# A change to a kernel

A Trainium2 kernel in Tile for eight cores. Each change is traced through the code before it is run; then its result is given, and at the end why.

## The inputs

From the reference program:

~~~python
kernel_name = 'mk_seq_postln_d2_jaxref_r8_0e98e3'
~~~

The reference program's inputs, by name, type and shape, before any split over the cores:

~~~text
L0_attn_x: bfloat16 [8, 256, 256]
L0_attn_w_qkv: bfloat16 [256, 768]
L0_attn_w_out: bfloat16 [256, 256]
L0_attn_ln_scale: bfloat16 [16]
L0_attn_ln_bias: bfloat16 [16]
L0_ffn_w_gate: bfloat16 [1024, 256]
L0_ffn_w_up: bfloat16 [1024, 256]
L0_ffn_w_down: bfloat16 [256, 1024]
L1_attn_wq: bfloat16 [256, 256]
L1_attn_wk: bfloat16 [256, 256]
L1_attn_wv: bfloat16 [256, 256]
L1_attn_wo: bfloat16 [256, 256]
L1_attn_rel_pos: bfloat16 [127, 8]
L1_ffn_router_w: bfloat16 [8, 256]
L1_ffn_w_gate: bfloat16 [8, 256, 176]
L1_ffn_w_up: bfloat16 [8, 256, 176]
L1_ffn_w_down: bfloat16 [8, 176, 256]
L1_ffn_sw_gate: bfloat16 [256, 704]
L1_ffn_sw_up: bfloat16 [256, 704]
L1_ffn_sw_down: bfloat16 [704, 256]
L1_ffn_shared_gate_w: bfloat16 [256]
~~~

## The kernel

This version passes the check below.

~~~python
from contextlib import ExitStack
import ml_dtypes
import numpy as np
import concourse.bass as bass
from concourse import mybir
from concourse.kernels.custom_comms.mesh import tile_mesh_allgather_device
_CORES = ("core_a", "core_b", "hbm")
BF = mybir.dt.bfloat16
F32 = mybir.dt.float32
ACT = mybir.ActivationFunctionType
ALU = mybir.AluOpType
AX = mybir.AxisListType
EPS = 1e-5
LIFT = 70.0
FLOOR = 1e-26
PHASE1 = """
p P 6 p P p 2 p P 1 P 6 p P T a p P a A A 3 a A a A a A a a a 6 A A 6 f D A A f A A A f T T f f f F F F q q 4 F F F q R 8 Q 3 Q 3 Q
"""
PHASE2 = """
a a a a a a a a A a A a A a A a A a A m A n A m A A n m n A A A n m n M m N n M m N N n M N n n
"""
PHASE3 = """
M N M N M N N N
"""
def input_shard_spec():
    return {"L0_attn_x": (_CORES, None, None)}
class _Table:
    def __init__(self):
        self.parts, self.off, self.pos = [], {}, 0
    def add(self, name, arr):
        arr = np.asarray(arr, np.float32)
        full = np.zeros((128, arr.shape[1]), np.float32)
        full[: arr.shape[0]] = arr
        self.parts.append(full)
        self.off[name] = (self.pos, arr.shape[0], arr.shape[1])
        self.pos += arr.shape[1]
    def data(self):
        return np.concatenate(self.parts, 1).astype(ml_dtypes.bfloat16)
def _tables():
    p = np.arange(128)
    d = p % 16
    early, late = _Table(), _Table()
    inv = 1.0 / 10000.0 ** (np.arange(0, 16, 2, dtype=np.float32) / 16)
    ang = np.arange(256, dtype=np.float32)[None, :] * inv[d % 8][:, None]
    early.add("cos", np.cos(ang))
    early.add("sin", np.where(d < 8, 1.0, -1.0)[:, None] * np.sin(ang))
    blk = (p[:, None] // 16 == p[None, :] // 16) / 16.0
    cen = np.eye(128) - blk
    early.add("center", cen)
    early.add("centerp", cen[np.where(d < 8, p + 8, p - 8)])
    early.add("mean", blk)
    early.add("ident", np.eye(128))
    early.add("ident2", 2 * np.eye(128))
    early.add("rep16", np.arange(16)[:, None] == d[None, :])
    early.add("mask2", np.stack([(p % 32) // 16 == v for v in range(2)], 1))
    early.add("mask4", np.stack([(p % 64) // 8 == v for v in range(4)], 1))
    early.add("sign", np.where(p % 64 < 32, 1.0, -1.0)[:, None])
    bound = np.stack([(p % 64 >= 32) & ((p % 32) // 8 == v) for v in range(4)], 1)
    early.add("bound", bound * -1.0 / np.sqrt(8.0) * (1 + 2.0**-7))
    sel = np.zeros((9, 256))
    sel[:8, :128] = np.arange(8)[:, None] == p[None, :] // 16
    sel[8, 128:] = 1
    late.add("sel", 0.5 * sel)
    src = np.clip(318 - np.arange(512), 0, 126)
    late.add("toep", np.arange(127)[:, None] == src[None, :])
    return early, late
def kernel(tc, ins, outs):
    nc = tc.nc
    pe, act, dve, pool = nc.tensor, nc.scalar, nc.vector, nc.gpsimd
    early, late = _tables()
    etab = nc.inline_tensor(early.data(), name="etab")
    ltab = nc.inline_tensor(late.data(), name="ltab")
    with ExitStack() as es:
        W = es.enter_context(tc.tile_pool(name="w", bufs=1))
        S = es.enter_context(tc.tile_pool(name="s", bufs=2))
        R2 = es.enter_context(tc.tile_pool(name="r2", bufs=3))
        R4 = es.enter_context(tc.tile_pool(name="r4", bufs=8))
        PC = es.enter_context(tc.tile_pool(name="pc", bufs=2, space=bass.MemoryType.PSUM))
        phase = es.enter_context(ExitStack())
        pools = {}
        def open_pools(**bufs):
            phase.close()
            for tag, n in bufs.items():
                pools[tag] = phase.enter_context(tc.tile_pool(name="p" + tag, bufs=n, space=bass.MemoryType.PSUM))
        def pa(name, dt=F32, n=1024):
            return pools["a"].tile([128, n], dt, name=name, tag="a")
        def pb(name, dt=F32, n=512):
            return pools["b"].tile([128, n], dt, name=name, tag="b")
        def pc_(name, dt=F32, n=512):
            return PC.tile([128, n], dt, name=name, tag="c")
        open_pools(z=1, b=5)
        pwz = pools["z"].tile([128, 512], F32, name="pwz")
        wz = W.tile([128, 512], BF, name="wz")
        wz1 = W.tile([128, 1], BF, name="wz1")
        dve.memset(wz1[:], 1.0)
        dve.memset(wz[:], 0.0)
        for i in range(8):
            pe.matmul(pwz[:], lhsT=wz[:, 0:128], rhs=wz[:], start=True, stop=True)
        wqkv = W.tile([128, 2, 768], BF, name="wqkv")
        wqs = ins["L0_attn_w_qkv"].rearrange("(k p) e -> p k e", p=128)
        act.dma_start(out=wqkv[:, :, 0:512], in_=wqs[:, :, 0:512])
        xT = W.tile([128, 2, 256], BF, name="xT")
        nc.sync.dma_start_transpose(out=xT[:], in_=ins["L0_attn_x"][0, :, :])
        ct = W.tile([128, early.pos], BF, name="ct")
        nc.sync.dma_start(out=ct[:], in_=etab[:, :])
        act.dma_start(out=wqkv[:, :, 512:768], in_=wqs[:, :, 512:768])
        lnv = W.tile([16, 2], BF, name="lnv")
        act.dma_start(out=lnv[:, 0:1], in_=ins["L0_attn_ln_scale"].rearrange("(p o) -> p o", o=1))
        act.dma_start(out=lnv[:, 1:2], in_=ins["L0_attn_ln_bias"].rearrange("(p o) -> p o", o=1))
        relp = W.tile([127, 8], BF, name="relp")
        act.dma_start(out=relp[:], in_=ins["L1_attn_rel_pos"][:, :])
        lt = W.tile([128, late.pos], BF, name="lt")
        act.dma_start(out=lt[:], in_=ltab[:, :])
        act.preload_act_table_set("natural_log_exp_and_others")
        x = W.tile([128, 2, 256], BF, name="x")
        nc.sync.dma_start(out=x[:], in_=ins["L0_attn_x"].rearrange("o (t p) e -> p (o t) e", p=128))
        wout = W.tile([128, 2, 256], BF, name="wout")
        nc.sync.dma_start(out=wout[:], in_=ins["L0_attn_w_out"].rearrange("(k p) e -> p k e", p=128))
        wgT = W.tile([128, 2, 1024], BF, name="wgT")
        wuT = W.tile([128, 2, 1024], BF, name="wuT")
        wdT = W.tile([128, 8, 256], BF, name="wdT")
        waT = W.tile([128, 4, 2, 256], BF, name="waT")
        for sn, dst in (("L0_ffn_w_gate", wgT), ("L0_ffn_w_up", wuT), ("L0_ffn_w_down", wdT)):
            nc.sync.dma_start_transpose(out=dst[:], in_=ins[sn][:, :])
        for i, n in enumerate(("wq", "wk", "wv", "wo")):
            nc.sync.dma_start_transpose(out=waT[:, i, :, :], in_=ins["L1_attn_" + n][:, :])
        rsg = W.tile([9, 256], BF, name="rsg")
        nc.sync.dma_start(out=rsg[0:8, :], in_=ins["L1_ffn_router_w"][:, :])
        nc.sync.dma_start(out=rsg[8:9, :], in_=ins["L1_ffn_shared_gate_w"].rearrange("(o d) -> o d", o=1))
        wg1 = W.tile([128, 2, 2112], BF, name="wg1")
        wu1 = W.tile([128, 2, 2112], BF, name="wu1")
        for t, en, sn in ((wg1, "L1_ffn_w_gate", "L1_ffn_sw_gate"), (wu1, "L1_ffn_w_up", "L1_ffn_sw_up")):
            for k in range(2):
                nc.sync.dma_start(
                    out=t[:, k, 0:1408].rearrange("p (e i) -> p e i", e=8),
                    in_=ins[en][:, k * 128 : (k + 1) * 128, :].rearrange("e p i -> p e i"),
                )
            nc.sync.dma_start(out=t[:, :, 1408:2112], in_=ins[sn].rearrange("(k p) i -> p k i", p=128))
        wd1 = W.tile([128, 17, 256], BF, name="wd1")
        nc.sync.dma_start(
            out=wd1[:, 0:11, :],
            in_=ins["L1_ffn_w_down"].rearrange("e i h -> (e i) h").rearrange("(p c) h -> p c h", p=128),
        )
        nc.sync.dma_start(out=wd1[:, 11:16, :], in_=ins["L1_ffn_sw_down"][0:640, :].rearrange("(c p) h -> p c h", p=128))
        nc.sync.dma_start(out=wd1[0:64, 16, :], in_=ins["L1_ffn_sw_down"][640:704, :])
        def cst(name, a=0, b=None):
            tab, til = (early, ct) if name in early.off else (late, lt)
            o, rows, cols = tab.off[name]
            return til[0:rows, o + a : o + (cols if b is None else b)]
        ident = cst("ident")
        epsb = W.tile([128, 1], F32, name="epsb")
        dve.memset(epsb[:], EPS)
        lift = W.tile([128, 1], F32, name="lift")
        dve.memset(lift[:], LIFT)
        mhalf = W.tile([128, 1], F32, name="mhalf")
        dve.memset(mhalf[:], -0.5)
        va0 = W.tile([128, 2, 16, 17], BF, name="va0")
        pool.memset(va0[:], 1.0)
        va1 = W.tile([128, 2, 32, 9], BF, name="va1")
        pool.memset(va1[:], 1.0)
        one = W.tile([128, 128], F32, name="one")
        pool.memset(one[:], 1.0)
        msk = W.tile([128, 11], F32, name="msk")
        dve.tensor_copy(msk[:, 0:2], cst("mask2"))
        dve.tensor_scalar(msk[:, 2:6], cst("mask4"), float(1.0 / np.sqrt(8.0)), None, ALU.mult)
        dve.tensor_copy(msk[:, 6:10], cst("bound"))
        dve.tensor_copy(msk[:, 10:11], cst("sign"))
        def feat(src, dst, eng):
            ps = pb("ft", BF, 1024)
            for k in range(2):
                pe.transpose(ps[:, k * 128 : (k + 1) * 128], src[:, k * 128 : (k + 1) * 128], ident)
            v = ps[:, 0:256].rearrange("p (k t) -> p k t", k=2)
            if eng is act:
                act.copy(dst, v)
            else:
                eng.tensor_copy(dst, v)
        def ln_stats(src, eps=EPS):
            st = R2.tile([128, 6], F32, name="st")
            mv = R2.tile([128, 2], F32, name="mv")
            dve.bn_stats(st[:], src)
            dve.bn_aggr(mv[:], st[:])
            ve = R2.tile([128, 1], F32, name="ve")
            dve.tensor_scalar(ve[:], mv[:, 1:2], eps, None, ALU.add)
            rs = R2.tile([128, 1], F32, name="rs")
            pool.tensor_tensor(rs[:], ve[:], mhalf[:], ALU.pow)
            return mv, rs
        def ln_apply(src, stats, name):
            mv, rs = stats
            hi = S.tile([128, 256], BF, name=name)
            dve.tensor_scalar(hi[:], src, mv[:, 0:1], rs[:], ALU.subtract, ALU.mult)
            return hi
        def ln_rest(src, stats, hi, name):
            low = S.tile([128, 256], BF, name=name)
            dve.scalar_tensor_tensor(low[:], src, stats[1][:], hi[:], ALU.mult, ALU.subtract)
            return low
        def spin(n):
            for _ in range(n):
                pe.matmul(pwz[:, 0:256], lhsT=wz[:, 0:128], rhs=wz[:, 0:256], start=True, stop=True)
        def residual(ps, parts, lhs=None):
            for i, r in enumerate(parts):
                pe.matmul(ps, lhsT=ident if lhs is None else lhs, rhs=r, start=i == 0, stop=False, skip_group_check=True)
        x1s, x2s, x3s = {}, {}, {}
        lnc = W.tile([128, 2], F32, name="lnc")
        qn = W.tile([128, 2, 256], BF, name="qn")
        km = W.tile([128, 2, 2, 256], BF, name="km")
        ropes = []
        def l0_project(t):
            tq = slice(t * 128, (t + 1) * 128)
            pp = pb("pp")
            for g in range(4):
                for k in range(2):
                    pe.matmul(pp[:, g * 128 : (g + 1) * 128], lhsT=wqkv[:, k, g * 128 : (g + 1) * 128], rhs=xT[:, k, tq], start=k == 0, stop=k == 1)
            ppv = pp[:].rearrange("p (g t) -> p g t", g=4)
            yield
            if t == 1:
                pln = pb("pln")
                pe.matmul(pln[:, 0:2], lhsT=cst("rep16"), rhs=lnv[:, :], start=True, stop=True)
                dve.tensor_copy(lnc[:], pln[:, 0:2])
            ra = R2.tile([128, 4, 128], BF, name="ra")
            rb = R2.tile([128, 4, 128], BF, name="rb")
            dve.tensor_tensor(ra[:], ppv, cst("cos")[:, tq].unsqueeze(1).broadcast_to([128, 4, 128]), ALU.mult)
            ropes.append(dve.tensor_tensor(rb[:], ppv, cst("sin")[:, tq].unsqueeze(1).broadcast_to([128, 4, 128]), ALU.mult))
            yield
            pc = pc_("pc")
            pe.matmul(pc[:], lhsT=cst("center"), rhs=ra[:].rearrange("p a b -> p (a b)"), start=True, stop=False)
            pe.matmul(pc[:], lhsT=cst("centerp"), rhs=rb[:].rearrange("p a b -> p (a b)"), start=False, stop=True)
            sq = R2.tile([128, 512], BF, name="sq")
            act.square(sq[:], pc[:])
            yield
            pvv = pb("pvv")
            pe.matmul(pvv[:], lhsT=cst("mean"), rhs=sq[:], start=True, stop=True)
            rstd = R2.tile([128, 512], F32, name="rstd")
            act.activation(rstd[:], pvv[:], ACT.Ln, bias=epsb[:])
            act.activation(rstd[:], rstd[:], ACT.Exp, scale=-0.5)
            yield
            tn = R2.tile([128, 512], F32, name="tn")
            dve.scalar_tensor_tensor(tn[:], pc[:], lnc[:, 0:1], rstd[:], ALU.mult, ALU.mult)
            act.activation(qn[:, :, tq], tn[:, 0:256].rearrange("p (a b) -> p a b", a=2), ACT.Identity, bias=lnc[:, 1:2])
            for v in range(2):
                dve.tensor_scalar(km[:, :, v, tq], tn[:, 256:512].rearrange("p (a b) -> p a b", a=2), lnc[:, 1:2], msk[:, v : v + 1], ALU.add, ALU.mult)
            yield
            pv = pb("pv")
            for k in range(2):
                pe.matmul(pv[:, 0:256], lhsT=xT[:, k, tq], rhs=wqkv[:, k, 512:768], start=k == 0, stop=k == 1)
            act.copy(va0[:, t, :, 0:16], pv[:, 0:256].rearrange("p (h d) -> p h d", d=16))
            yield
        masks = [None]
        def l0_attention(t):
            av = pc_("av")
            nk = t + 1
            hp = 4 // nk
            todo = []
            def scores(g0, X):
                tiles = [pb("sc0_%d" % i) for i in range(2)]
                heads = [[], []]
                for hh in range(hp):
                    g, v = (hh // 2, hh % 2) if t == 0 else (g0, hh)
                    for kc in range(nk):
                        for i in range(2):
                            r = 2 * X + i
                            rows = slice(32 * r, 32 * r + 32)
                            o = (hh * nk + kc) * 128
                            pe.matmul(
                                tiles[i][:, o : o + 128], lhsT=km[rows, g, v, kc * 128 : (kc + 1) * 128],
                                rhs=qn[rows, g, t * 128 : (t + 1) * 128], start=True, stop=True,
                            )
                            heads[i].append((g * 8 + 2 * r + v, kc, o))
                for i in range(2):
                    s2 = R4.tile([128, 512], F32, name="s2")
                    act.square(s2[:], tiles[i][:])
                    s4 = R4.tile([128, 512], BF, name="s4")
                    if t == 1 and i == 1 and X == 1:
                        act.square(s4[:], s2[:])
                    else:
                        dve.tensor_tensor(s4[:], s2[:], s2[:], ALU.mult)
                    s4v = s4[:].rearrange("p (n k c) -> p n k c", k=nk, c=128)[:, :, nk - 1, :]
                    masks[0] = pool.affine_select(s4v, s4v, [[0, 4 // nk], [1, 128]], ALU.is_ge, 0.0, base=0, channel_multiplier=-1)
                    todo.append((s4, heads[i]))
            def sums():
                for _ in range(2):
                    s4, heads = todo.pop(0)
                    for h, kc, o in sorted(heads):
                        pe.matmul(av[:, h * 17 : (h + 1) * 17], lhsT=s4[:, o : o + 128], rhs=va0[:, kc, h, :], start=kc == 0, stop=kc == nk - 1)
            pairs = [(g0, X) for g0 in range(nk) for X in range(2)]
            for i, p in enumerate(pairs):
                scores(*p)
                yield
            while todo:
                sums()
                yield
            avv = av[:, 0:272].rearrange("p (h d) -> p h d", d=17)
            rec = R2.tile([128, 16], F32, name="rec")
            dve.reciprocal(rec[:], avv[:, :, 16])
            at = R2.tile([128, 256], BF, name="at")
            dve.tensor_tensor(
                at[:].rearrange("p (h d) -> p h d", d=16), avv[:, :, 0:16], rec[:].unsqueeze(2).broadcast_to([128, 16, 16]), ALU.mult
            )
            yield
            atT = S.tile([128, 2, 128], BF, name="atT")
            feat(at, atT[:], act)
            po = pb("po")
            residual(po[:, 0:256], [x[:, t, :]])
            for k in range(2):
                pe.matmul(po[:, 0:256], lhsT=atT[:, k, :], rhs=wout[:, k, :], start=False, stop=k == 1, skip_group_check=True)
            yield
            st = ln_stats(po[:, 0:256])
            yield
            hi = ln_apply(po[:, 0:256], st, "x1")
            x1s[t] = hi, ln_rest(po[:, 0:256], st, hi, "x1l")
            yield
        rT = W.tile([128, 2, 9], BF, name="rT")
        def router_weights():
            prt = pb("prt", BF, 1024)
            for k in range(2):
                pe.transpose(prt[:, k * 16 : k * 16 + 9], rsg[:, k * 128 : (k + 1) * 128], ident[0:9, 0:9])
            dve.tensor_copy(rT[:], prt[:, 0:32].rearrange("p (k n) -> p k n", k=2)[:, :, 0:9])
            yield
        ebias = W.tile([128, 2, 256], BF, name="ebias")
        fhl = W.tile([127, 2, 128], BF, name="fhl")
        inrange = W.tile([128, 1], F32, name="inrange")
        def bias_table():
            fcol = W.tile([127, 1], F32, name="fcol")
            with tc.issue_after(ropes[1].ins):
                dve.reduce_sum(fcol[:], relp[:], axis=AX.X)
            ff = W.tile([127, 128], F32, name="ff")
            dve.tensor_scalar(ff[:], one[0:127, :], fcol[:], 0.125, ALU.mult, ALU.mult)
            dve.tensor_copy(fhl[:, 0, :], ff[:])
            dve.tensor_tensor(fhl[:, 1, :], ff[:], fhl[:, 0, :], ALU.subtract)
            yield
            pt = pb("pt")
            for i in range(2):
                pe.matmul(pt[:], lhsT=fhl[:, i, :], rhs=cst("toep"), start=i == 0, stop=i == 1)
            yield
            nfmax = W.tile([128, 1], F32, name="nfmax")
            dve.tensor_reduce(nfmax[:], pt[:, 191:320], AX.X, ALU.max, negate=True)
            low = W.tile([128, 1], F32, name="low")
            dve.tensor_reduce(low[:], pt[:, 191:320], AX.X, ALU.min)
            pool.tensor_tensor(low[:], low[:], nfmax[:], ALU.add)
            pool.tensor_scalar(inrange[:], low[:], -80.0, None, ALU.is_ge)
            skew = W.tile([128, 512], BF, name="skew")
            act.activation(skew[:], pt[:], ACT.Exp, bias=nfmax[:])
            skd = nc.dram_tensor("skew_dram", [129 * 512], BF, kind="Internal")
            nc.sync.dma_start(out=skd[0 : 128 * 512].rearrange("(p c) -> p c", c=512), in_=skew[:])
            for kc in range(2):
                st = 255 - kc * 128
                nc.sync.dma_start(
                    out=ebias[:, kc, :], in_=skd[st : st + 511 * 128].rearrange("(p c) -> p c", c=511)[:, 0:256]
                )
            yield
        def gated(weights, xt, chunks, P, out, pg, pu):
            for ps, w in ((pg, weights[0]), (pu, weights[1])):
                for i, c in enumerate(chunks):
                    for k in range(2):
                        pe.matmul(ps[0:P, i * 128 : (i + 1) * 128], lhsT=w[:, k, c], rhs=xt[:, k, :], start=k == 0, stop=k == 1)
            m = len(chunks) * 128
            th = R2.tile([128, 512], BF, name="th")
            act.activation(th[0:P, 0:m], pg[0:P, 0:m], ACT.Tanh, scale=0.5)
            w = R2.tile([128, 512], BF, name="gw")
            dve.scalar_tensor_tensor(w[0:P, 0:m], th[0:P, 0:m], 1.0, pg[0:P, 0:m], ALU.add, ALU.mult)
            dve.tensor_tensor(out, w[0:P, 0:m], pu[0:P, 0:m], ALU.mult)
        def l0_ffn(t):
            x1, x1l = x1s[t]
            x1T = S.tile([128, 2, 128], BF, name="x1T")
            feat(x1, x1T[:], act)
            py = pc_("py")
            residual(py[:, 0:256], [x1[:], x1l[:]], cst("ident2"))
            h0 = S.tile([128, 8, 128], BF, name="h0")
            yield
            for c in range(0, 8, 4):
                pg, pu = pb("pg"), pb("pu")
                gated((wgT, wuT), x1T, [slice(i * 128, (i + 1) * 128) for i in range(c, c + 4)], 128, h0[:, c : c + 4, :].rearrange("p a b -> p (a b)"), pg, pu)
                yield
            for c in range(8):
                pe.matmul(py[:, 0:256], lhsT=h0[:, c, :], rhs=wdT[:, c, :], start=False, stop=c == 7, skip_group_check=True)
            yield
            st = ln_stats(py[:, 0:256], 4 * EPS)
            yield
            hi = ln_apply(py[:, 0:256], st, "x2")
            x2s[t] = hi, ln_rest(py[:, 0:256], st, hi, "x2l")
            yield
        qa = W.tile([128, 4, 256], BF, name="qa")
        kb = W.tile([128, 4, 256], BF, name="kb")
        km1 = W.tile([128, 4, 4, 256], BF, name="km1")
        kab = W.tile([128, 2, 4], F32, name="kab")
        kq = W.tile([128, 4], F32, name="kq")
        waD = W.tile([128, 2, 2, 512], BF, name="waD")
        def twice():
            for w in range(2):
                for k in range(2):
                    with tc.issue_after(masks[0].ins):
                        pool.tensor_copy(
                            waD[:, w, k, :].rearrange("p (a d b) -> p a d b", a=8, d=2),
                            waT[:, w, k, :].rearrange("p (a b) -> p a b", a=8).unsqueeze(2).broadcast_to([128, 8, 2, 32]),
                        )
            yield
        def l1_project(t):
            tq = slice(t * 128, (t + 1) * 128)
            x2T = S.tile([128, 2, 128], BF, name="x2T")
            feat(x2s[t][0], x2T[:], act)
            yield
            ps = []
            for w in (1, 0):
                ps.append(pb("pkq%d" % w))
                for G in range(4):
                    for k in range(2):
                        pe.matmul(ps[-1][:, G * 128 : (G + 1) * 128], lhsT=waD[:, w, k, G * 128 : (G + 1) * 128], rhs=x2T[:, k, :], start=k == 0, stop=k == 1)
            pkv, pqv = [p[:].rearrange("p (g q) -> p g q", g=4) for p in ps]
            act.copy(kb[:, :, tq], pkv)
            dve.tensor_reduce(kab[:, t, :], pkv, AX.X, ALU.max, apply_absolute_value=True)
            qf = R2.tile([128, 4, 128], BF, name="qf")
            act.copy(qf[:], pqv)
            if t:
                dve.tensor_tensor(kab[:, 0, :], kab[:, 0, :], kab[:, 1, :], ALU.max)
                for a in (32, 96):
                    dve.tensor_copy(kq[a : a + 32, :], kab[a : a + 32, 0, :])
            else:
                dve.tensor_copy(kq[:], one[:, 0:4])
            yield
            pv1 = pb("pv1")
            for k in range(2):
                pe.matmul(pv1[:, 0:256], lhsT=x2T[:, k, :], rhs=waT[:, 2, k, :], start=k == 0, stop=k == 1)
            act.copy(va1[:, t, :, 0:8], pv1[:, 0:256].rearrange("p (h d) -> p h d", d=8))
            def keys(j):
                eng = dve if j < 2 else pool
                eng.tensor_scalar(km1[:, j, :, tq], kb[:, :, tq], msk[:, 2 + j : 3 + j], msk[:, 6 + j : 7 + j], ALU.mult, ALU.add)
            def queries(a, b):
                dve.scalar_tensor_tensor(qa[:, a:b, tq], qf[:, a:b, :], msk[:, 10:11], qf[:, a:b, :], ALU.mult, ALU.max)
                if t:
                    for j in range(a, b):
                        dve.tensor_scalar(qa[:, j, :], qa[:, j, :], kq[:, j : j + 1], None, ALU.mult)
            keys(0)
            queries(0, 1)
            keys(1)
            keys(2)
            keys(3)
            queries(1, 4)
            yield
        def l1_attention(t):
            x2, x2l = x2s[t]
            tq = slice(t * 128, (t + 1) * 128)
            av = pc_("av1")
            todo = []
            def scores(G, jp):
                ps = pa("sc1")
                heads = []
                for hh in range(2):
                    j = 2 * jp + hh
                    for kc in range(2):
                        for i in range(2):
                            rows = slice(64 * i, 64 * i + 64)
                            o = i * 512 + hh * 256
                            if kc == 0:
                                heads.append((8 * G + 4 * i + j, o))
                            pe.matmul(
                                ps[:, o + kc * 128 : o + (kc + 1) * 128], lhsT=km1[rows, j, G, kc * 128 : (kc + 1) * 128],
                                rhs=qa[rows, G, tq], start=True, stop=True,
                            )
                e = R4.tile([128, 1024], BF, name="e")
                act.activation(e[:], ps[:], ACT.Exp, bias=lift[:])
                ev = e[:].rearrange("p (n k q) -> p n k q", n=4, k=2)
                dve.tensor_tensor(ev, ev, ebias[:, :, tq].unsqueeze(1).broadcast_to([128, 4, 2, 128]), ALU.mult)
                todo.append((e, heads))
            def sums():
                e, heads = todo.pop(0)
                for h, o in heads:
                    for kc in range(2):
                        pe.matmul(
                            av[:, h * 9 : (h + 1) * 9], lhsT=e[:, o + kc * 128 : o + (kc + 1) * 128], rhs=va1[:, kc, h, :],
                            start=kc == 0, stop=kc == 1,
                        )
            for i in range(8):
                scores(i // 2, i % 2)
                if i > 1:
                    sums()
                yield
            sums()
            sums()
            yield
            yield from l1_output(t, av, x2, x2l, True)
        sound = [W.tile([1, 1], mybir.dt.int32, name="sound%d" % t) for t in range(2)]
        def l1_output(t, av, x2, x2l, check):
            avv = av[:, 0:288].rearrange("p (h d) -> p h d", d=9)
            rec = R2.tile([128, 32], F32, name="rec1")
            dve.tensor_scalar(rec[:], avv[:, :, 8], 1e-30, None, ALU.max)
            if check:
                least = R2.tile([128, 1], F32, name="least")
                dve.tensor_reduce(least[:], rec[:], AX.X, ALU.min)
                ok = R2.tile([128, 1], BF, name="ok")
                dve.scalar_tensor_tensor(ok[:], least[:], FLOOR, inrange[:], ALU.is_ge, ALU.mult)
            dve.reciprocal(rec[:], rec[:])
            at = R2.tile([128, 256], BF, name="at1")
            dve.tensor_tensor(
                at[:].rearrange("p (h d) -> p h d", d=8), avv[:, :, 0:8], rec[:].unsqueeze(2).broadcast_to([128, 32, 8]), ALU.mult
            )
            yield
            atT = S.tile([128, 2, 128], BF, name="at1T")
            feat(at, atT[:], dve)
            po = pb("po1")
            if check:
                pe.matmul(po[0:1, 256:257], lhsT=ok[:], rhs=wz1[:], start=True, stop=True)
                dve.tensor_copy(sound[t][:], po[0:1, 256:257])
            residual(po[:, 0:256], [x2[:], x2l[:]])
            for k in range(2):
                pe.matmul(po[:, 0:256], lhsT=atT[:, k, :], rhs=waT[:, 3, k, :], start=False, stop=k == 1, skip_group_check=True)
            yield
            st = ln_stats(po[:, 0:256])
            yield
            hi = ln_apply(po[:, 0:256], st, "x3")
            x3s[t] = hi, ln_rest(po[:, 0:256], st, hi, "x3l")
            yield
        def l1_attention_true_max(t):
            tq = slice(t * 128, (t + 1) * 128)
            pt = pb("pt")
            for i in range(2):
                pe.matmul(pt[:], lhsT=fhl[:, i, :], rhs=cst("toep"), start=i == 0, stop=i == 1)
            row = R4.tile([128, 512], F32, name="row", tag="e")
            dve.tensor_copy(row[:], pt[:, ::-1])
            rowd = nc.dram_tensor("row_dram%d" % t, [129 * 512], F32, kind="Internal")
            nc.sync.dma_start(out=rowd[0 : 128 * 512].rearrange("(p c) -> p c", c=512), in_=row[:])
            bq = R4.tile([128, 256], F32, name="bq", tag="s2")
            o = 256 - t * 128
            nc.sync.dma_start(out=bq[:], in_=rowd[o : o + 511 * 128].rearrange("(p c) -> p c", c=511)[:, 0:256])
            av = pc_("av1")
            for h in range(32):
                G, i, j = h // 8, h // 4 % 2, h % 4
                rows = slice(64 * i, 64 * i + 32)
                ps = pa("sc2")
                pe.matmul(ps[:, 0:256], lhsT=qa[rows, G, tq], rhs=km1[rows, j, G, :], start=True, stop=True)
                sc = R4.tile([128, 256], F32, name="sc", tag="e")
                dve.tensor_tensor(sc[:], ps[:, 0:256], bq[:], ALU.add)
                nmax = R2.tile([128, 1], F32, name="nmax")
                dve.tensor_reduce(nmax[:], sc[:], AX.X, ALU.max, negate=True)
                e = R4.tile([128, 256], BF, name="e2", tag="s4")
                act.activation(e[:], sc[:], ACT.Exp, bias=nmax[:])
                eT = R4.tile([128, 2, 128], BF, name="e2T", tag="s4")
                feat(e, eT[:], dve)
                for kc in range(2):
                    pe.matmul(av[:, h * 9 : (h + 1) * 9], lhsT=eT[:, kc, :], rhs=va1[:, kc, h, :], start=kc == 0, stop=kc == 1)
            for _ in l1_output(t, av, *x2s[t], False):
                pass
        x4s = {}
        def moe(t, redo=False):
            v = {}
            def groups():
                for c0 in range(0, 16, 4):
                    yield c0, 4, 128
                yield 16, 1, 64
            def gates():
                x3T = v["x3T"] = S.tile([128, 2, 128], BF, name="x3T")
                feat(x3s[t][0], x3T[:], act)
                yield
                hp = v["hp"] = S.tile([128, 17, 128], BF, name="hp")
                for c0, m, P in groups():
                    cols = [slice(c, 1408, 11) if c < 11 else slice(1408 + (c - 11) * 128, 1408 + (c - 11) * 128 + P) for c in range(c0, c0 + m)]
                    pg = pa("pg")
                    gated((wg1, wu1), x3T, cols, P, hp[0:P, c0 : c0 + m, :].rearrange("p a b -> p (a b)"), pg[:, 0:512], pg[:, 512:1024])
                    yield
            def combine():
                x3T = v["x3T"]
                plg = pb("plg")
                for k in range(2):
                    pe.matmul(plg[:, 0:9], lhsT=x3T[:, k, :], rhs=rT[:, k, :], start=k == 0, stop=k == 1)
                lg = R2.tile([128, 9], F32, name="lg")
                dve.tensor_copy(lg[:], plg[:, 0:9])
                mx = R2.tile([128, 8], F32, name="mx")
                dve.max(mx[:], lg[:, 0:8])
                nm = R2.tile([128, 1], F32, name="nm")
                dve.tensor_scalar(nm[:], mx[:, 0:1], -1.0, None, ALU.mult)
                ee = R2.tile([128, 9], F32, name="ee")
                act.activation(ee[:, 8:9], lg[:, 8:9], ACT.Tanh, scale=0.5)
                act.activation(ee[:, 0:8], lg[:, 0:8], ACT.Exp, bias=nm[:])
                me = R2.tile([128, 8], F32, name="me")
                dd = R2.tile([128, 1], F32, name="dd")
                cb = R2.tile([128, 9], BF, name="cb")
                dve.tensor_scalar(cb[:, 8:9], ee[:, 8:9], 0.5, 0.5, ALU.mult, ALU.add)
                dve.scalar_tensor_tensor(me[:], lg[:, 0:8], mx[:, 1:2], ee[:, 0:8], ALU.is_ge, ALU.mult, accum_out=dd[:])
                rd = R2.tile([128, 1], F32, name="rd")
                dve.reciprocal(rd[:], dd[:])
                dve.tensor_scalar(cb[:, 0:8], me[:], rd[:], None, ALU.mult)
                yield
                pct = pb("pct", BF, 1024)
                pe.transpose(pct[0:9, 0:128], cb[:], ident)
                combT = R2.tile([9, 128], BF, name="combT")
                dve.tensor_copy(combT[:], pct[0:9, 0:128])
                yield
                pcb = pb("pcb")
                for i in range(2):
                    pe.matmul(pcb[:, i * 128 : (i + 1) * 128], lhsT=cst("sel", i * 128, (i + 1) * 128), rhs=combT[:], start=True, stop=True)
                cB = S.tile([128, 2, 128], BF, name="cB")
                act.copy(cB[:].rearrange("p a b -> p (a b)"), pcb[:, 0:256])
                pz = pa("pz") if redo else pc_("pz")
                residual(pz[:, 0:256], [r[:] for r in x3s[t]])
                h1 = S.tile([128, 17, 128], BF, name="h1")
                hp = v["hp"]
                yield
                for c0, m, P in groups():
                    for a, b, i in ((c0, min(c0 + m, 11), 0), (max(c0, 11), c0 + m, 1)):
                        if b > a:
                            eng = pool if not redo and (t == 0 or c0 == 4) else dve
                            eng.tensor_tensor(
                                h1[0:P, a:b, :], hp[0:P, a:b, :], cB[0:P, i, :].unsqueeze(1).broadcast_to([P, b - a, 128]), ALU.mult
                            )
                    for c in range(c0, c0 + m):
                        pe.matmul(pz[:, 0:256], lhsT=h1[0:P, c, :], rhs=wd1[0:P, c, :], start=False, stop=c == 16, skip_group_check=True)
                    yield
                x4s[t] = ln_apply(pz[:, 0:256], ln_stats(pz[:, 0:256]), "x4")
                yield
            return gates, combine
        def run(make, text, live, last=True):
            with tc.manual_schedule(engines={mybir.EngineType.PE}):
                for c in text.split():
                    if c.isdigit():
                        spin(int(c))
                        continue
                    if c not in live:
                        live[c] = make[c]()
                    assert next(live[c], "end") != "end", c
            for c, g in live.items():
                assert not last or next(g, "end") == "end", c
        def finish(t):
            x4 = x4s[t]
            good = nc.values_load(sound[t][0:1, 0:1], min_val=0, max_val=128)
            with tc.If(good < 128):
                l1_attention_true_max(t)
                for g in moe(t, True):
                    for _ in g():
                        pass
                pool.tensor_copy(x4[:], x4s[t][:])
            tile_mesh_allgather_device(tc, everys[t][:], x4[:], "R p f -> S p R f", replica_groups=[list(range(8))])
            nc.sync.dma_start(out=outs[0].rearrange("r (t p) e -> p r t e", p=128)[:, :, t, :], in_=everys[t][:])
        run(
            {
                "p": lambda: l0_project(0), "P": lambda: l0_project(1), "a": lambda: l0_attention(0), "A": lambda: l0_attention(1),
                "f": lambda: l0_ffn(0), "F": lambda: l0_ffn(1), "q": lambda: l1_project(0), "Q": lambda: l1_project(1),
                "T": bias_table, "R": router_weights, "D": twice,
            },
            PHASE1,
            {},
        )
        everys = [W.tile([128, 8, 256], BF, name="every%d" % t) for t in range(2)]
        for t in range(2):
            pool.tensor_copy(everys[t][:, 0, 0:1], x2s[1][0][:, 0:1])
        open_pools(a=2, b=2)
        moes = [moe(0), moe(1)]
        steps = {
            "a": lambda: l1_attention(0), "A": lambda: l1_attention(1),
            "m": moes[0][0], "n": moes[0][1], "M": moes[1][0], "N": moes[1][1],
        }
        live = {}
        run(steps, PHASE2, live, False)
        finish(0)
        run(steps, PHASE3, live)
        finish(1)
~~~

## The check

Each version is built for the chip and then run in the instruction-level simulator with its race detector on. The run must end, and the outputs must be finite and agree with the reference within bounds. A version can fail by a data race, a semaphore race, a deadlock, NaN or inf, wrong values, a read of memory that it has not written, or a refusal by the build. The simulator fills memory that was never written with NaN and refuses most reads of bytes that still belong to an earlier tile. Tile gives a tile its slot at its first write; tiles of one tag take their slots in the order in which the code first writes them, while other ready work may be reordered; a deadlock over slots is found when the kernel is built.

## Change 1, to the kernel above

~~~diff
--- before.py
+++ after.py
@@ -17,10 +17,10 @@
 p P 6 p P p 2 p P 1 P 6 p P T a p P a A A 3 a A a A a A a a a 6 A A 6 f D A A f A A A f T T f f f F F F q q 4 F F F q R 8 Q 3 Q 3 Q
 """
 PHASE2 = """
-a a a a a a a a A a A a A a A a A a A m A n A m A A n m n A A A n m n M m N n M m N N n M N n n
+a a a a a a a a A a A a A a A a A a A m A n A m A A n m n A A A n m n M m N n M m N N n M N n n M N M N M N N
 """
 PHASE3 = """
-M N M N M N N N
+N
 """
 def input_shard_spec():
     return {"L0_attn_x": (_CORES, None, None)}
~~~

### Trace

1. Hunk by hunk.
 - `PHASE2`: the tail `n n` is followed by seven new letters, `M N M N M N N`. They drive `moe(1)`: `M` touches tag `a` PSUM, `hp`, `th` and `gw`. `N` touches `h1`, `cB` and `pz` (tag `c`).
 - `PHASE3`: `M N M N M N N N` becomes `N`. No tile, shape or operand changes. Only the place of `finish(0)` in the stream moves.

2. Do the step counts still satisfy `assert next(live[c], "end") != "end"`?
 - `gates` yields once after `feat` and once per group (c0 = 0, 4, 8, 12, 16), so 6 times.
 - `combine` yields after `cb`, after `combT`, after `h1` is declared, five times for groups, and once after `x4s[t] = ...`, so 9 times.
 - `l1_attention` yields 8 + 1 + 4 = 13 times.
 - The old `PHASE2` holds a 13, A 13, m 6, n 9, M 3, N 4. The new one holds M 3+3 = 6 and N 4+4 = 8. `PHASE3` then gives N its ninth step.
 - At the end `assert not last or next(g, "end") == "end", c` finds every generator exhausted. The first run passes `False` for `last`, so the unfinished N raises nothing there. The counts close.

3. Does any N read `hp` before M writes it? The moved letters run M4 N5 M5 N6 M6 N7 N8.
 - First trip: M4 writes chunks 8–11. N5 reads chunks 4–7, written by M3.
 - Middle: N6 reads 8–11 from M4, and N7 reads 12–15 from M5.
 - Last: N8 reads chunk 16, rows 0:64, from M6 (`yield 16, 1, 64`).
 The relative order is exactly the old concatenated order, and each read follows its write.

4. What is live when `finish(0)` is reached? `x4 = x4s[t]` needs n9, which is the second letter of the old tail `n n`, before the additions. `sound[0]` was written in attention's `l1_output`. Both names exist. `x4s[1]` is written by N9 in `PHASE3`, before `finish(1)` reads it.

5. Can tag `c` (two slots) deadlock around the `tc.If`? First-write order is `av1(0)`, `av1(1)`, `pz(0)`, `pz(1)`, then the redo's `av1`.
 - `pz(0)` has its last read in n9, so the redo takes that slot.
 - `pz(1)` stays live over the If, now with its accumulation finished by `stop=c == 16` in N8. Its only later accesses are N9's `ln_stats` and `ln_apply`.
 - The redo's own `pz` uses `pa("pz") if redo`, so it never asks for a third `c` slot. This closes.

6. Tag `a`, two slots. M6's `pg` is consumed by `gated` (tanh, `scalar_tensor_tensor`, `tensor_tensor`) before N8, and nothing later holds it. In the redo, `sc2` tiles rotate, then five `pg` tiles, then `pz` after the gates are done. Tag `b` is held across the If by nobody: `pcb` is read by `act.copy` in N3. No slot cycle appears.

7. SBUF slots, `S` with two buffers. The redo writes third tiles of `x3T`, `hp`, `cB`, `h1`, `x3`, `x3l` and `at1T`. The uses by `moe(0)` ended in n9. The uses of `x3T(1)`, `hp(1)`, `cB(1)` and `h1(1)` end at M6 or N8, so even fewer tiles cross the If than would with M4–M6 behind it. For `x4` the order is `x4(0)`, the redo's `x4`, then `x4(1)` in N9. The redo's one is released after `pool.tensor_copy(x4[:], x4s[t][:])`, so N9 has a slot. The `R2` temporaries with three buffers carry nothing across.

8. Could the accumulation in `pz(1)` be disturbed by another group's start? The Trainium skill's PSUM page says `first_mm` clears bits over the whole 2 KiB bank. `pc_` makes 512 fp32 columns, a full bank, so no other tile shares it. The start comes from `residual` at N3 alone, and N8 completes the sum before the If.

9. Does N9 alone in `manual_schedule(engines={PE})` matter? N9 issues `bn_stats`, `bn_aggr`, `tensor_scalar` and a Pool `pow`, with no PE work, so the block orders nothing. The builder's handling of an empty PE block is not printed; no printed line requires one.

10. The two allgathers now lie closer together. They read `x4(0)` and `x4(1)` and fill separate `everys[0]` and `everys[1]`. The helper's body is left out. Its calls keep their order, arguments and tiles, and only the work between them shrinks.

11. Weighing: no count, slot or read fails. The riskiest new access is N9's read of `pz(1)` after the whole If. It is closed by `pz = pa("pz") if redo else pc_("pz")`, which leaves `pz(1)` its own slot. The effect expected is a later first allgather, hence a cost in time and not in values. The forecast is a pass.

Verdict before the run: it passes the check (chance of passing: 93 in 100).

### Result

The version passed the check.

## Why change 1 passed

A near version deadlocked:

~~~text
concourse.bass_interp.DeadlockException: Deadlock detected!
Tile x4_2245 (needed by I-1560, BassTileConditionalBlock from kernel.py::622) is waiting for a slot of tag 'x4' (without tag= or offset=, a tile's tag is its name) of pool 's' (bufs=2); all of that tag's slots are held by x4_1461, x4_1543.
If the tiles on a line above must be live at the same time, raise bufs= for their tag or give some of them another tag.
Core 0, ins I-2253, InstRemoteDMABroadcastHostgenTriggerAnt from custom_comms/mesh.py::144 deadlocked waiting for instruction I-2247, InstTensorCopy from kernel.py::627 to complete in instruction I-2253
[cut]
~~~

From that version to this one:

~~~diff
--- before.py
+++ after.py
@@ -18,7 +18,8 @@
 """
 PHASE2 = """
-a a a a a a a a A a A a A a A a A a A m A n A m A A n m n A A A n m n M m N n M m N N n M N n n M N M N M N N N
+a a a a a a a a A a A a A a A a A a A m A n A m A A n m n A A A n m n M m N n M m N N n M N n n M N M N M N N
 """
 PHASE3 = """
+N
 """
 def input_shard_spec():
~~~

The tight place is tag `x4` in pool `s`, which has `bufs=2`. `x4(0)` is written in n9 and must live through the `tc.If`, because `pool.tensor_copy(x4[:], x4s[t][:])` writes it inside and the allgather reads it afterwards. The redo calls `moe(t, True)`, whose `ln_apply(..., "x4")` needs a second slot. Both slots are then taken, so `x4(1)` must not yet hold one.

The single `N` in `PHASE3` secures this. N8 ends `PHASE2` with only the sum in `pz(1)`. N9, which writes `x4(1)`, runs after `finish(0)`, when the redo's tile has been released by the copy.

The near version put that ninth `N` at the end of `PHASE2`. Its message says `x4_2245`, needed by the `BassTileConditionalBlock`, waits while all slots are held by `x4_1461` and `x4_1543`; these are `x4(0)` and `x4(1)`, the only two `x4` tiles that the code writes before the first block. Neither could be freed: the first is needed inside and after the block, the second only by `finish(1)`, behind it.

The rule comes from the message: tiles of one tag live together cannot outnumber its slots. The code supplies the count, three against two there and two here.

On a chip. No chip run of this version is shown, and a pass in the simulator leaves that open.

The trace in hindsight. Step 7 decided it: it gave the order as `x4(0)`, the redo's `x4`, then `x4(1)`, and named the copy that releases the redo's tile. One phrase is false: step 11 calls N9's read of `pz(1)` after the If a new access, but in the kernel above N3 already stood in `PHASE2` and N9 in `PHASE3`, so `pz(1)` crossed the same block there. Recounted: M 3+3 = 6, N 4+4 = 8 plus one, with `combine` yielding nine times. Step 11 ranked the read of `pz(1)` as the riskiest access; the near run shows the `x4` slots were the tight place, which step 7 had already closed. Step 10 rested on the left-out allgather helper and step 9 on unprinted handling of a block without PE work; the pass settles the first for the simulator only and the second for the build. No timing is shown, so the cost of the later first allgather stays open.

To carry over. When steps of an interleaved schedule move across a conditional redo, count for each tag the tiles live across the block plus those the redo holds at one time: a sum above `bufs` deadlocks when, as in the near version, none of the tiles live across the block can be freed before it, though a sum within it is not yet proof; here one step that writes `x4` decided it.
